# A change to a kernel

A Trainium2 kernel in Tile for eight cores. Each change is traced through the code before it is run; then its result is given, and at the end why.

## The inputs

From the reference program:

~~~python
kernel_name = 'mk_decoder_preln_d1_seqx_r4_874529'
~~~

The reference program's inputs, by name, type and shape, before any split over the cores:

~~~text
x: bfloat16 [2, 1024, 256]
ctx_1024: bfloat16 [2, 77, 256]
L0_attn_g1: bfloat16 [256]
L0_attn_Wq: bfloat16 [1024, 256]
L0_attn_Wkv: bfloat16 [128, 256]
L0_attn_Wout: bfloat16 [256, 1024]
L0_attn_g2: bfloat16 [256]
L0_xattn_W_q: bfloat16 [256, 256]
L0_xattn_b_q: bfloat16 [256]
L0_xattn_W_k: bfloat16 [256, 256]
L0_xattn_b_k: bfloat16 [256]
L0_xattn_W_v: bfloat16 [256, 256]
L0_xattn_b_v: bfloat16 [256]
L0_xattn_W_out: bfloat16 [256, 256]
L0_xattn_b_out: bfloat16 [256]
L0_ffn_w_router: bfloat16 [256, 4]
L0_ffn_w_v: bfloat16 [4, 256, 2048]
L0_ffn_w_proj: bfloat16 [4, 1024, 256]
~~~

## The kernel

This version passes the check below. Lines that stand in the diff are not repeated here, as marked.

~~~python
import math
import concourse.bass as bass
import concourse.tile as tile
from concourse import masks, mybir
A = mybir.AluOpType
AF = mybir.ActivationFunctionType
BF = mybir.dt.bfloat16
F32 = mybir.dt.float32
X = mybir.AxisListType.X
EPS = 1e-5
def bc(ap, axis, n):
    sh = list(ap.shape)
    sh[axis] = n
    return ap.broadcast_to(sh)
def input_shard_spec():
    return {"x": ("core_a", None, None), "ctx_1024": ("core_a", None, None)}
def kernel(tc, ins, outs):
    nc = tc.nc
    out = outs[0]
    pid = nc.partition_id()
    j = nc.snap(pid % 4) if hasattr(nc, "snap") else pid % 4
# ... lines 22 to 220 stand in the diff
                    n_ = 128 - lo
                    sp = big()
                    for par in range(2):
                        T.matmul(sp[:, par * 512:par * 512 + 4 * n_].rearrange("p (m q) -> p m q", m=4),
# ... lines 225 to 270 stand in the diff
                             start=(o == 0 and t == 0), stop=True, skip_group_check=True)
            k2 = c.tile([128, 2, 77], BF, name="k2")
            for o in range(2):
# ... lines 274 to 281 stand in the diff
                    pu = big()
                    for hh in range(2):
                        T.matmul(pu[:, hh * 512:hh * 512 + 308], lhsT=wx["q"][:, o, t * 128:(t + 1) * 128],
# ... lines 285 to 336 stand in the diff
                    for tt in range(2):
# ... lines 338 to 347 stand in the diff
            o2 = w.tile([128, 16, 16], BF, name="o2")
# ... lines 349 to 407 stand in the diff
            cc.remote_dma_broadcast_einops(every[:], y[:].rearrange("p a b -> p (a b)"), remote_sem=recv,
                                           repeat="R p f -> S p R f")
            cc.wait_inc(recv, 16, acquire=[every[:]])
        ov = out[:].rearrange("b (t p j) d -> p b j t d", t=2, p=128, j=4)
        for b in range(2):
            for jj in range(4):
                nc.sync.dma_start(out=ov[:, b, jj], in_=every[:, b * 4 + jj, :].rearrange("p (t d) -> p t d", t=2))
~~~

## The check

Each version is built for the chip and then run in the instruction-level simulator with its race detector on. The run must end, and the outputs must be finite and agree with the reference within bounds. A version can fail by a data race, a semaphore race, a deadlock, NaN or inf, wrong values, a read of memory that it has not written, or a refusal by the build. The simulator fills memory that was never written with NaN and refuses most reads of bytes that still belong to an earlier tile. Tile gives a tile its slot at its first write; tiles of one tag take their slots in the order in which the code first writes them, while other ready work may be reordered; a deadlock over slots is found when the kernel is built. The race detector takes semaphore waits and drains, with what follows from them, as order. Queue order serves between TensorE's matmuls and transposes, except in the row-tile case below; on another engine it does not order a compute instruction's write after an earlier compute instruction's read, whatever the distance. It also counts as data races, when nothing orders them, two engines on one PSUM bank and 32-partition quadrant, reads included; two matmuls from different row tiles of one tiling mode into one bank and quadrant; and two Pool instructions in which different Q7 cores both read or both write the same 16 partitions, the cores being counted from each operand's start partition. A wait on an engine's compute instruction covers its earlier compute instructions. Most reads of SBUF or PSUM bytes last written under another tensor's name are refused, padding included.

## Change 1, to the kernel above

~~~diff
--- before.py
+++ after.py
@@ -22,199 +22,217 @@
     x, ctx = ins["x"], ins["ctx_1024"]
     V, S, G, T = nc.vector, nc.scalar, nc.gpsimd, nc.tensor
     with tc.sbuf_pool(name="c", bufs=1) as c, tc.sbuf_pool(name="w", bufs=2) as w, \
-            tc.psum_pool(name="ps", bufs=2) as ps:
-        def big(name="S", dt=F32):
-            return ps.tile([128, 1024 if dt == F32 else 2048], dt, name=name, tag="S")
-        def misc(dt=F32, name="misc"):
-            return ps.tile([128, 512 if dt == F32 else 1024], dt, name=name, tag="misc")
-        def acc(dt=F32, name="acc"):
-            return ps.tile([128, 512], dt, name=name, tag="acc")
+            tc.psum_pool(name="ps", bufs=4) as ps:
+        def big(dt=F32):
+            return ps.tile([128, 1024 if dt == F32 else 2048], dt, name="S", tag="S")
+        S.preload_act_table_set("natural_log_exp_and_others")
         xo = c.tile([128, 2, 256], BF, name="xo")
         xk = c.tile([128, 8, 256], BF, name="xk")
         wq = c.tile([128, 8, 256], BF, name="wq")
         wkv = c.tile([128, 256], BF, name="wkv")
         xs = x[0].rearrange("(i j) d -> j i d", j=4)
-        nc.sync.dma_start(out=xo[:], in_=xs[bass.ds(j, 1)].rearrange("j (t p) d -> p (j t) d", p=128))
-        nc.sync.dma_start(out=xk[:], in_=x[0].rearrange("(k p) d -> p k d", p=128))
-        nc.sync.dma_start(out=wkv[:], in_=ins["L0_attn_Wkv"][:, :])
-        nc.sync.dma_start(out=wq[:], in_=ins["L0_attn_Wq"][:].rearrange("(m p) d -> p m d", p=128))
+        xsj = xs[bass.ds(j, 1)].rearrange("j (t p) d -> p (j t) d", p=128)
+        xkv = x[0].rearrange("(k p) d -> p k d", p=128)
+        sy = nc.sync
+        nc.scalar.dma_start(out=wkv[:], in_=ins["L0_attn_Wkv"][:, :])
+        wqv = ins["L0_attn_Wq"][:].rearrange("(m p) d -> p m d", p=128)
+        nc.scalar.dma_start(out=wq[:], in_=wqv)
+        sy.dma_start(out=xk[:, 0:4, :], in_=xkv[:, 0:4, :])
+        sy.dma_start(out=xo[:], in_=xsj)
         g1 = c.tile([128, 2], BF, name="g1")
-        nc.sync.dma_start(out=g1[:], in_=ins["L0_attn_g1"][:].rearrange("(t p) -> p t", p=128), )
+        sy.dma_start(out=g1[:], in_=ins["L0_attn_g1"][:].rearrange("(t p) -> p t", p=128), )
+        sy.dma_start(out=xk[:, 4:8, :], in_=xkv[:, 4:8, :])
         wout = c.tile([128, 2, 1024], BF, name="wout")
-        nc.sync.dma_start(out=wout[:], in_=ins["L0_attn_Wout"][:].rearrange("(t p) d -> p t d", p=128))
+        sy.dma_start(out=wout[:], in_=ins["L0_attn_Wout"][:].rearrange("(t p) d -> p t d", p=128))
+        cx = c.tile([77, 256], BF, name="cx")
+        sy.dma_start(out=cx[:], in_=ctx[0])
+        wx = {}
+        for n in ("k", "q", "v", "out"):
+            wx[n] = c.tile([128, 2, 256], BF, name="wx" + n)
+            sy.dma_start(out=wx[n][:], in_=ins["L0_xattn_W_" + n][:].rearrange("(t p) d -> p t d", p=128))
+        bq = c.tile([128, 2], BF, name="bq")
+        sy.dma_start(out=bq[:], in_=ins["L0_xattn_b_q"][:].rearrange("(t p) -> p t", p=128))
+        bk = c.tile([128, 2], BF, name="bk")
+        sy.dma_start(out=bk[:], in_=ins["L0_xattn_b_k"][:].rearrange("(t p) -> p t", p=128))
+        bvb = c.tile([77, 256], BF, name="bvb")
+        sy.dma_start(out=bvb[:], in_=bc(ins["L0_xattn_b_v"][:].unsqueeze(0), 0, 77))
         g2b = c.tile([128, 256], BF, name="g2b")
-        nc.sync.dma_start(out=g2b[:], in_=bc(ins["L0_attn_g2"][:].unsqueeze(0), 0, 128))
-        cx = c.tile([77, 256], BF, name="cx")
-        nc.scalar.dma_start(out=cx[:], in_=ctx[0])
-        wx = {}
-        for n in ("q", "k", "v", "out"):
-            wx[n] = c.tile([128, 2, 256], BF, name="wx" + n)
-            nc.scalar.dma_start(out=wx[n][:], in_=ins["L0_xattn_W_" + n][:].rearrange("(t p) d -> p t d", p=128))
-        bq = c.tile([128, 2], BF, name="bq")
-        nc.scalar.dma_start(out=bq[:], in_=ins["L0_xattn_b_q"][:].rearrange("(t p) -> p t", p=128))
-        bk = c.tile([128, 2], BF, name="bk")
-        nc.scalar.dma_start(out=bk[:], in_=ins["L0_xattn_b_k"][:].rearrange("(t p) -> p t", p=128))
-        bvb = c.tile([77, 256], BF, name="bvb")
-        nc.scalar.dma_start(out=bvb[:], in_=bc(ins["L0_xattn_b_v"][:].unsqueeze(0), 0, 77))
+        sy.dma_start(out=g2b[:], in_=bc(ins["L0_attn_g2"][:].unsqueeze(0), 0, 128))
         bob = c.tile([128, 256], BF, name="bob")
-        nc.scalar.dma_start(out=bob[:], in_=bc(ins["L0_xattn_b_out"][:].unsqueeze(0), 0, 128))
+        sy.dma_start(out=bob[:], in_=bc(ins["L0_xattn_b_out"][:].unsqueeze(0), 0, 128))
         wr = c.tile([128, 2, 4], BF, name="wr")
-        nc.scalar.dma_start(out=wr[:], in_=ins["L0_ffn_w_router"][:].rearrange("(t p) e -> p t e", p=128))
+        sy.dma_start(out=wr[:], in_=ins["L0_ffn_w_router"][:].rearrange("(t p) e -> p t e", p=128))
         wv, wp = [], []
         for e in range(4):
             t_ = c.tile([128, 2, 2048], BF, name=f"wv{e}")
-            nc.sync.dma_start(out=t_[:], in_=ins["L0_ffn_w_v"][e].rearrange("(t p) h -> p t h", p=128))
+            sy.dma_start(out=t_[:], in_=ins["L0_ffn_w_v"][e].rearrange("(t p) h -> p t h", p=128))
             wv.append(t_)
             t_ = c.tile([128, 8, 256], BF, name=f"wp{e}")
-            nc.sync.dma_start(out=t_[:], in_=ins["L0_ffn_w_proj"][e].rearrange("(t p) h -> p t h", p=128))
+            sy.dma_start(out=t_[:], in_=ins["L0_ffn_w_proj"][e].rearrange("(t p) h -> p t h", p=128))
             wp.append(t_)
         ident = c.tile([128, 128], BF, name="ident")
         masks.make_identity(nc, ident[:])
         jt = c.tile([128, 32], F32, name="jt")
-        nc.gpsimd.iota(jt[:], pattern=[[4, 32]], base=0, channel_multiplier=-1,
-                       allow_small_or_imprecise_dtypes=True)
+        G.iota(jt[:], pattern=[[4, 32]], base=0, channel_multiplier=-1, allow_small_or_imprecise_dtypes=True)
+        epsb = c.tile([128, 1], F32, name="epsb")
+        G.memset(epsb[:], EPS)
+        eps2 = c.tile([128, 1], F32, name="eps2")
+        G.memset(eps2[:], EPS * EPS)
+        mhalf = c.tile([128, 1], F32, name="mhalf")
+        G.memset(mhalf[:], -0.5)
         sel = c.tile([128, 2], BF, name="sel")
         G.memset(sel[:], 0.0)
         G.memset(sel[0:64, 0:1], 1.0)
         G.memset(sel[64:128, 1:2], 1.0)
+        E16 = c.tile([16, 1024], BF, name="E16")
+        V.memset(E16[:], 1.0)
+        G.affine_select(out=E16[:], in_=E16[:], pattern=[[1, 1024]], compare_op=A.is_ge, fill=0.0, base=0, channel_multiplier=-64)
+        G.affine_select(out=E16[:], in_=E16[:], pattern=[[-1, 1024]], compare_op=A.is_ge, fill=0.0, base=63, channel_multiplier=64)
         bm = c.tile([128, 8], BF, name="bm")
         G.memset(bm[:], 1.0)
         G.affine_select(out=bm[:], in_=bm[:], pattern=[[-16, 8]], compare_op=A.is_ge, fill=0.0, base=0, channel_multiplier=1)
         G.affine_select(out=bm[:], in_=bm[:], pattern=[[16, 8]], compare_op=A.is_ge, fill=0.0, base=15, channel_multiplier=-1)
-        E16 = c.tile([16, 1024], BF, name="E16")
-        G.memset(E16[:], 1.0)
-        G.affine_select(out=E16[:], in_=E16[:], pattern=[[1, 1024]], compare_op=A.is_ge, fill=0.0, base=0, channel_multiplier=-64)
-        G.affine_select(out=E16[:], in_=E16[:], pattern=[[-1, 1024]], compare_op=A.is_ge, fill=0.0, base=63, channel_multiplier=64)
         iota4 = c.tile([128, 4], F32, name="iota4")
         G.iota(iota4[:], pattern=[[1, 4]], base=0, channel_multiplier=0, allow_small_or_imprecise_dtypes=True)
-        epsb = c.tile([128, 1], F32, name="epsb")
-        G.memset(epsb[:], EPS)
-        eps2 = c.tile([128, 1], F32, name="eps2")
-        G.memset(eps2[:], EPS * EPS)
-        jcol_i = c.tile([128, 1], mybir.dt.int32, name="jcol_i")
-        jcol = c.tile([128, 1], F32, name="jcol")
+        vaug = c.tile([128, 8, 65], BF, name="vaug")
+        V.memset(vaug[:], 1.0)
         mask = c.tile([128, 32], BF, name="mask")
         thr = c.tile([128, 4, 32], F32, name="thr")
         for jj in range(4):
             V.tensor_scalar(thr[:, jj, :], jt[:], float(jj), 0.0, A.add, A.is_ge)
         V.tensor_copy(mask[:], thr[:, bass.ds(j, 1), :].rearrange("p a b -> p (a b)"))
-        def stats(src_, mv, n=128):
+        ptiles = {}
+        for d in range(4):
+            ptiles[d] = [c.tile([128, 8, 128], BF, name=f"P{d}_{b}") for b in range(4 if d == 0 else 2)]
+            for t_ in ptiles[d]:
+                if d:
+                    V.memset(t_[:, :, 0:32 * d], 0.0)
+        lg = []
+        for t in range(2):
+            t_ = c.tile([128, 8], F32, name=f"lg{t}")
+            V.memset(t_[:], -3.0e38)
+            lg.append(t_)
+        def stats(src_, mv):
             st = w.tile([128, 6], F32, name="st", bufs=4)
-            V.bn_stats(st[:n], src_)
-            V.bn_aggr(mv, st[:n])
-        def rstd(dst, var, k=1.0, bias=epsb, n=128):
-            S.activation(dst, var, AF.Ln, bias=bias[:n], scale=k)
+            V.bn_stats(st[:], src_)
+            V.bn_aggr(mv, st[:])
+        def rstd_act(dst, var, k=1.0, bias=epsb):
+            S.activation(dst, var, AF.Ln, bias=bias[:], scale=k)
             S.activation(dst, dst, AF.Exp, scale=-0.5)
+        def rstd(dst, var):
+            ve = w.tile([128, 1], F32, name="ve")
+            V.tensor_scalar(ve[:], var, EPS, None, A.add)
+            G.tensor_tensor(dst, ve[:], mhalf[:], A.pow)
+        def cp(eng, d, s_):
+            if eng is S:
+                S.copy(d, s_)
+            else:
+                eng.tensor_copy(d, s_)
+        def transp(dst, blocks, eng):
+            for b0 in range(0, len(blocks), 8):
+                bl = blocks[b0:b0 + 8]
+                pt = big(BF)
+                for n_, (b, k) in enumerate(bl):
+                    T.transpose(pt[:, n_ * 128:n_ * 128 + k], b, ident[:k, :k])
+                cp(eng, dst[:, b0 * 128:(b0 + len(bl)) * 128], pt[:, :len(bl) * 128])
         mv = c.tile([128, 10, 2], F32, name="mv")
         rx = c.tile([128, 10], F32, name="rx")
+        g1f = c.tile([128, 2], F32, name="g1f")
         xnT = c.tile([128, 2, 1024], BF, name="xnT")
         xoT = c.tile([128, 2, 256], BF, name="xoT")
+        wkvT = c.tile([128, 2, 128], BF, name="wkvT")
+        wqT = c.tile([128, 2, 1024], BF, name="wqT")
+        khT = c.tile([128, 1024], BF, name="khT")
+        qh = c.tile([128, 8, 256], BF, name="qh")
+        woutT = c.tile([128, 8, 256], BF, name="woutT")
         def src(i):
             return xo[:, i, :] if i < 2 else xk[:, i - 2, :]
-        for grp in ((0, 1), (2, 3, 4, 5), (6, 7, 8, 9)):
+        def ln_group(grp):
+            lo, hi = grp[0], grp[-1] + 1
             for i in grp:
                 stats(src(i), mv[:, i, :])
-            lo, hi = grp[0], grp[-1] + 1
-            rstd(rx[:, lo:hi], mv[:, lo:hi, 1], 1.0 + EPS, eps2)
-            pt = big(dt=BF)
+            rstd_act(rx[:, lo:hi], mv[:, lo:hi, 1], 1.0 + EPS, eps2)
+            pt = big(BF)
             for n_, i in enumerate(grp):
-                xn = w.tile([128, 256], BF, name="xn", bufs=3)
+                xn = w.tile([128, 256], BF, name="xn", bufs=4)
                 V.tensor_scalar(xn[:], src(i), mv[:, i, 0:1], rx[:, i:i + 1], A.subtract, A.mult)
                 for t in range(2):
                     o = (t * len(grp) + n_) * 128
                     T.transpose(pt[:, o:o + 128], xn[:, t * 128:(t + 1) * 128], ident[:])
             for t in range(2):
                 n_ = len(grp) * 128
-                d = xoT[:, t, :] if lo == 0 else xnT[:, t, (lo - 2) * 128:(hi - 2) * 128]
-                V.tensor_scalar(d, pt[:, t * n_:(t + 1) * n_], g1[:, t:t + 1], None, A.mult)
-        def transp(dst, blocks, eng=None):
-            for b0 in range(0, len(blocks), 8):
-                bl = blocks[b0:b0 + 8]
-                pt = misc(BF)
-                for n_, (b, k) in enumerate(bl):
-                    T.transpose(pt[:, n_ * 128:n_ * 128 + k], b, ident[:k, :k])
-                nc.any.tensor_copy(dst[:, b0 * 128:(b0 + len(bl)) * 128], pt[:, :len(bl) * 128])
-        wkvT = c.tile([128, 2, 128], BF, name="wkvT")
-        transp(wkvT[:].rearrange("p a b -> p (a b)"), [(wkv[:, t * 128:(t + 1) * 128], 128) for t in range(2)])
-        wqT = c.tile([128, 2, 1024], BF, name="wqT")
-        transp(wqT[:].rearrange("p a b -> p (a b)"),
-               [(wq[:, m, t * 128:(t + 1) * 128], 128) for t in range(2) for m in range(8)])
-        khT = c.tile([128, 1024], BF, name="khT")
-        vaug = c.tile([128, 8, 65], BF, name="vaug")
-        G.memset(vaug[:], 1.0)
-        for grp in range(2):
-            pk = acc()
+                d = xoT[:, t, lo * 128:hi * 128] if lo < 2 else xnT[:, t, (lo - 2) * 128:(hi - 2) * 128]
+                S.activation(d, pt[:, t * n_:(t + 1) * n_], AF.Copy, scale=g1f[:, t:t + 1])
+        def kv_group(grp):
+            pk = big()
             for n_ in range(4):
                 kb = grp * 4 + n_
                 for t in range(2):
                     T.matmul(pk[:, n_ * 128:(n_ + 1) * 128], lhsT=xnT[:, t, kb * 128:(kb + 1) * 128], rhs=wkvT[:, t, :],
                              start=(n_ == 0 and t == 0), stop=True, skip_group_check=True)
-            pkv = pk[:].rearrange("p (n two d) -> p n two d", n=4, two=2)
+            pkv = pk[:, 0:512].rearrange("p (n two d) -> p n two d", n=4, two=2)
             sq = w.tile([128, 4, 64], F32, name="sq")
             S.activation(sq[:], pkv[:, :, 0, :], AF.Square)
             ss = w.tile([128, 4], F32, name="ss")
             V.tensor_reduce(ss[:], sq[:], X, A.add)
             V.tensor_scalar(ss[:], ss[:], 1e-24, None, A.max)
             S.activation(ss[:], ss[:], AF.Ln)
-            S.activation(ss[:], ss[:], AF.Exp, scale=-0.5)
-            V.tensor_scalar(ss[:], ss[:], 4.0, None, A.mult)
+            S.activation(ss[:], ss[:], AF.Exp, scale=-0.5, bias=ln4[:])
             kh = w.tile([128, 4, 2, 64], BF, name="kh")
             for dup in range(2):
                 V.tensor_tensor(kh[:, :, dup, :], pkv[:, :, 0, :], bc(ss[:].unsqueeze(2), 2, 64), A.mult)
-            V.tensor_copy(vaug[:, grp * 4:grp * 4 + 4, 0:64], pkv[:, :, 1, :])
-            transp(khT[:, grp * 512:(grp + 1) * 512], [(kh[:, n_].rearrange("p a b -> p (a b)"), 128) for n_ in range(4)])
-        qh = c.tile([128, 8, 256], BF, name="qh")
-        qraw = c.tile([128, 8, 256], BF, name="qraw")
-        ssq = misc()
-        for mm in range(0, 8, 4):
+            S.copy(vaug[:, grp * 4:grp * 4 + 4, 0:64], pkv[:, :, 1, :])
+            transp(khT[:, grp * 512:(grp + 1) * 512],
+                   [(kh[:, n_].rearrange("p a b -> p (a b)"), 128) for n_ in range(4)], S)
+        def q_tile(t):
             pq = big()
-            for n_ in range(4):
-                m = mm + n_
-                for t in range(2):
-                    T.matmul(pq[:, n_ * 256:(n_ + 1) * 256], lhsT=wqT[:, t, m * 128:(m + 1) * 128], rhs=xoT[:, t, :],
-                             start=(t == 0 and n_ % 2 == 0), stop=True, skip_group_check=True)
-            qr = qraw[:, mm:mm + 4, :].rearrange("p a b -> p (a b)")
-            V.tensor_copy(qr, pq[:])
-            sq2 = w.tile([128, 4, 256], BF, name="sq2")
+            for m in range(8):
+                for tt in range(2):
+                    T.matmul(pq[:, m * 128:(m + 1) * 128], lhsT=wqT[:, tt, m * 128:(m + 1) * 128],
+                             rhs=xoT[:, tt, t * 128:(t + 1) * 128],
+                             start=(tt == 0 and m % 4 == 0), stop=True, skip_group_check=True)
+            sq2 = w.tile([128, 8, 128], BF, name="sq2")
             S.activation(sq2[:].rearrange("p a b -> p (a b)"), pq[:], AF.Square)
-            for n_ in range(4):
-                for t in range(2):
-                    T.matmul(ssq[:, t * 16 + (mm + n_) * 2:t * 16 + (mm + n_) * 2 + 2], lhsT=sq2[:, n_, t * 128:(t + 1) * 128],
-                             rhs=sel[:], start=(mm == 0 and n_ == 0 and t == 0), stop=True, skip_group_check=True)
-        rq = c.tile([128, 32], F32, name="rq")
-        rqb = c.tile([128, 32], BF, name="rqb")
-        V.tensor_scalar(rq[:], ssq[:, 0:32], 1e-24 / 256.0, None, A.max)
-        S.activation(rq[:], rq[:], AF.Ln)
-        S.activation(rq[:], rq[:], AF.Exp, scale=-0.5)
-        V.tensor_scalar(rqb[:], rq[:], 4.0, None, A.mult)
-        rT = c.tile([16, 256], BF, name="rT")
-        prt = misc(BF)
-        for t in range(2):
-            T.transpose(prt[0:16, t * 128:(t + 1) * 128], rqb[:, t * 16:(t + 1) * 16], ident[:])
-        V.tensor_copy(rT[:], prt[0:16, 0:256])
-        for t in range(2):
+            qr = w.tile([128, 8, 128], BF, name="qr")
+            V.tensor_copy(qr[:].rearrange("p a b -> p (a b)"), pq[:])
+            ssq = big()
+            for m in range(8):
+                T.matmul(ssq[:, 2 * m:2 * m + 2], lhsT=sq2[:, m, :], rhs=sel[:], start=(m == 0), stop=True,
+                         skip_group_check=True)
+            rq = w.tile([128, 16], F32, name="rq")
+            V.tensor_scalar(rq[:], ssq[:, 0:16], 1e-24 / 256.0, None, A.max)
+            S.activation(rq[:], rq[:], AF.Ln)
+            rqb = w.tile([128, 16], BF, name="rqb")
+            S.activation(rqb[:], rq[:], AF.Exp, scale=-0.5, bias=ln4[:])
+            prt = big(BF)
+            T.transpose(prt[0:16, 0:128], rqb[:], ident[:])
+            rT = w.tile([16, 128], BF, name="rT")
+            V.tensor_copy(rT[:], prt[0:16, 0:128])
             pr = big()
             for m in range(8):
                 T.matmul(pr[:, m * 128:(m + 1) * 128], lhsT=E16[:, m * 128:(m + 1) * 128],
-                         rhs=rT[:, t * 128:(t + 1) * 128], start=(m % 4 == 0), stop=True, skip_group_check=True)
-            V.tensor_tensor(qh[:, :, t * 128:(t + 1) * 128], pr[:].rearrange("p (m q) -> p m q", m=8),
-                            qraw[:, :, t * 128:(t + 1) * 128], A.mult)
-        woutT = c.tile([128, 8, 256], BF, name="woutT")
-        transp_blocks = [(wout[:, t, kt * 128:(kt + 1) * 128], 128) for kt in range(8) for t in range(2)]
-        transp(woutT[:].rearrange("p a b -> p (a b)"), transp_blocks)
-        ptiles = {}
-        for d in range(4):
-            ptiles[d] = [c.tile([128, 8, 128], BF, name=f"P{d}_{b}") for b in range(3 if d == 0 else 1)]
-            for t_ in ptiles[d]:
-                if d:
-                    G.memset(t_[:], 0.0)
-        cnt = [0]
-        ao = []
+                         rhs=rT[:], start=(m % 4 == 0), stop=True, skip_group_check=True)
+            for mh in range(2):
+                V.tensor_tensor(qh[:, mh * 4:mh * 4 + 4, t * 128:(t + 1) * 128],
+                                pr[:, mh * 512:(mh + 1) * 512].rearrange("p (m q) -> p m q", m=4),
+                                qr[:, mh * 4:mh * 4 + 4, :], A.mult)
+        ln4 = c.tile([128, 1], F32, name="ln4")
+        G.memset(ln4[:], math.log(4.0))
+        V.tensor_copy(g1f[:], g1[:])
+        transp(wkvT[:].rearrange("p a b -> p (a b)"), [(wkv[:, t * 128:(t + 1) * 128], 128) for t in range(2)], S)
+        ln_group((2, 3, 4, 5))
+        ln_group((0,))
+        transp(wqT[:].rearrange("p a b -> p (a b)"),
+               [(wq[:, m, t * 128:(t + 1) * 128], 128) for t in range(2) for m in range(8)], S)
+        kv_group(0)
+        q_tile(0)
+        cnt = {0: 0, 1: 0, 2: 0, 3: 0}
         def attention(t):
             on = c.tile([128, 16, 64], BF, name=f"on{t}")
             for mh in range(2):
-                pv = [acc() for _ in range(2)]
-                kbs = list(range(4 * t + 4))[::-1]
+                pv = big()
+                kbs = list(range(4 * t + 4))
+                kbs = kbs[4 * t:] + kbs[:4 * t]
                 for kb in kbs:
                     d = max(kb - 4 * t, 0)
                     lo = 32 * d
@@ -225,46 +243,48 @@
                                  lhsT=khT[par * 64:par * 64 + 64, kb * 128:(kb + 1) * 128],
                                  rhs=qh[par * 64:par * 64 + 64, mh * 4:mh * 4 + 4, t * 128 + lo:t * 128 + 128],
                                  start=True, stop=True)
-                    if d:
-                        P = ptiles[d][0]
-                    else:
-                        P = ptiles[0][cnt[0] % 3]
-                        cnt[0] += 1
-                    Pv = P[:].rearrange("p (m a) q -> p a m q", a=2)
-                    for par in range(2):
-                        S.activation(Pv[:, par, :, lo:128],
-                                     sp[:, par * 512:par * 512 + 4 * n_].rearrange("p (m q) -> p m q", m=4), AF.Exp)
+                    P = ptiles[d][cnt[d] % len(ptiles[d])]
+                    cnt[d] += 1
+                    Pv = P[:].rearrange("p (a m) q -> p a m q", a=2)
+                    S.activation(P[:, :, lo:128], sp[:].rearrange("p (a f) -> p a f", a=2)[:, :, 0:4 * n_], AF.Exp) \
+                        if d == 0 else \
+                        S.activation(P[:, :, lo:128], sp[:, 0:1024].rearrange("p (a f) -> p a f", a=2)[:, :, 0:4 * n_]
+                                     .rearrange("p a (m q) -> p a m q", m=4), AF.Exp)
                     if kb >= 4 * t:
-                        G.tensor_tensor(P[:, :, lo:lo + 32], P[:, :, lo:lo + 32],
-                                        bc(mask[:].unsqueeze(1), 1, 8), A.mult)
-                    for h in range(8):
-                        T.matmul(pv[h // 4][:, (h % 4) * 65:(h % 4) * 65 + 65], lhsT=P[:, h, :], rhs=vaug[:, kb, :],
-                                 start=(kb == kbs[0] and h % 4 == 0), stop=(kb == kbs[-1]), skip_group_check=True)
-                for g in range(2):
-                    pvv = pv[g][:, 0:260].rearrange("p (h d) -> p h d", h=4)
-                    rl = w.tile([128, 4], F32, name="rl")
-                    V.reciprocal(rl[:], pvv[:, :, 64])
-                    h0 = mh * 8 + g * 4
-                    V.tensor_tensor(on[:, h0:h0 + 4, :], pvv[:, :, 0:64], bc(rl[:].unsqueeze(2), 2, 64), A.mult)
+                        G.tensor_tensor(P[:, :, lo:lo + 32], P[:, :, lo:lo + 32], bc(mask[:].unsqueeze(1), 1, 8), A.mult)
+                    for s_ in range(8):
+                        o = (s_ // 4) * 512 + (s_ % 4) * 65
+                        T.matmul(pv[:, o:o + 65], lhsT=P[:, s_, :], rhs=vaug[:, kb, :],
+                                 start=(kb == kbs[0] and s_ % 4 == 0), stop=(kb == kbs[-1]), skip_group_check=True)
+                pvv = pv[:].rearrange("p (a f) -> p a f", a=2)[:, :, 0:260].rearrange("p a (m d) -> p a m d", m=4)
+                rl = w.tile([128, 2, 4], F32, name="rl")
+                V.reciprocal(rl[:], pvv[:, :, :, 64])
+                onv = on[:].rearrange("p (m a) d -> p a m d", a=2)
+                for par in range(2):
+                    V.tensor_tensor(onv[:, par, mh * 4:mh * 4 + 4, :], pvv[:, par, :, 0:64],
+                                    bc(rl[:, par].unsqueeze(2), 2, 64), A.mult)
+            return on
+        def outproj(on):
             oT = w.tile([128, 8, 128], BF, name="oT")
-            transp(oT[:].rearrange("p a b -> p (a b)"),
-                   [(on[:, 2 * m:2 * m + 2, :].rearrange("p a b -> p (a b)"), 128) for m in range(8)])
-            po = acc()
+            for mh in range(2):
+                transp(oT[:, mh * 4:mh * 4 + 4, :].rearrange("p a b -> p (a b)"),
+                       [(on[:, 2 * m:2 * m + 2, :].rearrange("p a b -> p (a b)"), 128) for m in range(mh * 4, mh * 4 + 4)], V)
+            po = big()
             for m in range(8):
                 T.matmul(po[:, 0:256], lhsT=oT[:, m, :], rhs=woutT[:, m, :], start=(m == 0), stop=(m == 7))
             return po
         def xprep():
             ctxT = c.tile([128, 2, 77], BF, name="ctxT")
-            pt = misc(BF)
+            pt = big(BF)
             for t in range(2):
                 T.transpose(pt[:, t * 128:t * 128 + 77], cx[:, t * 128:(t + 1) * 128], ident[:77, :77])
-            V.tensor_copy(ctxT[:], pt[:].rearrange("p (t k) -> p t k", k=128)[:, 0:2, 0:77])
+            V.tensor_copy(ctxT[:], pt[:, 0:256].rearrange("p (t k) -> p t k", k=128)[:, :, 0:77])
             wT = {}
             for n in ("k", "v", "out"):
                 wT[n] = c.tile([128, 2, 256], BF, name="wT" + n)
                 transp(wT[n][:].rearrange("p a b -> p (a b)"),
-                       [(wx[n][:, o, t * 128:(t + 1) * 128], 128) for t in range(2) for o in range(2)])
-            pk = misc()
+                       [(wx[n][:, o, t * 128:(t + 1) * 128], 128) for t in range(2) for o in range(2)], V)
+            pk = big()
             for o in range(2):
                 for t in range(2):
                     T.matmul(pk[:, o * 77:(o + 1) * 77], lhsT=wT["k"][:, t, o * 128:(o + 1) * 128], rhs=ctxT[:, t, :],
@@ -274,8 +294,7 @@
                 V.tensor_scalar(k2[:, o, :], pk[:, o * 77:(o + 1) * 77], bk[:, o:o + 1], None, A.add)
             kz = c.tile([128, 2, 8, 77], BF, name="kz")
             for o in range(2):
-                G.tensor_tensor(kz[:, o], bc(k2[:, o, :].unsqueeze(1), 1, 8),
-                                bc(bm[:].unsqueeze(2), 2, 77), A.mult)
+                G.tensor_tensor(kz[:, o], bc(k2[:, o, :].unsqueeze(1), 1, 8), bc(bm[:].unsqueeze(2), 2, 77), A.mult)
             U = c.tile([128, 2, 16, 77], BF, name="U")
             for t in range(2):
                 for o in range(2):
@@ -285,52 +304,51 @@
                                  rhs=kz[:, o, hh * 4:hh * 4 + 4, :].rearrange("p a b -> p (a b)"), start=True, stop=True)
                     V.tensor_copy(U[:, t, o * 8:o * 8 + 8, :].rearrange("p (a b) k -> p a (b k)", a=2),
                                   pu[:].rearrange("p (a f) -> p a f", a=2)[:, :, 0:308])
-            pc = misc()
+            pc = big()
             for h in range(16):
                 o = h // 8
                 T.matmul(pc[0:77, h:h + 1], lhsT=kz[:, o, h % 8, :], rhs=bq[:, o:o + 1], start=(h == 0), stop=True,
                          skip_group_check=True)
             ec = c.tile([77, 16], F32, name="ec")
             S.activation(ec[:], pc[0:77, 0:16], AF.Exp, scale=0.25)
-            pv = misc()
+            pv = big()
             for t in range(2):
                 T.matmul(pv[0:77, 0:256], lhsT=ctxT[:, t, :], rhs=wT["v"][:, t, :], start=(t == 0), stop=(t == 1))
             v2 = w.tile([77, 256], F32, name="v2")
             V.tensor_tensor(v2[:], pv[0:77, 0:256], bvb[:], A.add)
             v2a = c.tile([77, 16, 17], BF, name="v2a")
-            V.tensor_tensor(v2a[:, :, 0:16], v2[:].rearrange("p (h d) -> p h d", d=16),
-                            bc(ec[:].unsqueeze(2), 2, 16), A.mult)
-            V.tensor_copy(v2a[:, :, 16], ec[:])
+            G.tensor_tensor(v2a[:, :, 0:16], v2[:].rearrange("p (h d) -> p h d", d=16), bc(ec[:].unsqueeze(2), 2, 16), A.mult)
+            G.tensor_copy(v2a[:, :, 16], ec[:])
             return U, v2a, wT["out"]
-        def ln_T(xsrc, dst):
+        def ln_T(xsrc, dst, eng):
             mvv = w.tile([128, 2], F32, name="mvv")
             stats(xsrc, mvv[:])
             r = w.tile([128, 1], F32, name="rr")
             rstd(r[:], mvv[:, 1:2])
             xn = w.tile([128, 256], BF, name="xn2")
             V.tensor_scalar(xn[:], xsrc, mvv[:, 0:1], r[:], A.subtract, A.mult)
-            pt = misc(BF)
+            pt = big(BF)
             for t in range(2):
                 T.transpose(pt[:, t * 128:(t + 1) * 128], xn[:, t * 128:(t + 1) * 128], ident[:])
-            V.tensor_copy(dst, pt[:, 0:256].rearrange("p (t q) -> p t q", t=2))
+            cp(eng, dst, pt[:, 0:256].rearrange("p (t q) -> p t q", t=2))
             return xn
-        U, v2a, woxT = xprep()
         x2 = c.tile([128, 2, 256], F32, name="x2")
         xeT = c.tile([128, 2, 4, 256], BF, name="xeT")
         def chain(t, po):
             mvv = w.tile([128, 2], F32, name="mvv")
             stats(po[:, 0:256], mvv[:])
+            t1 = w.tile([128, 256], F32, name="t1")
+            V.scalar_tensor_tensor(t1[:], po[:, 0:256], mvv[:, 0:1], g2b[:], A.subtract, A.mult)
             r = w.tile([128, 1], F32, name="rr")
             rstd(r[:], mvv[:, 1:2])
-            t1 = w.tile([128, 256], F32, name="t1")
-            V.scalar_tensor_tensor(t1[:], po[:, 0:256], mvv[:, 0:1], g2b[:], A.subtract, A.mult)
             x1 = w.tile([128, 256], F32, name="x1")
             V.scalar_tensor_tensor(x1[:], t1[:], r[:], xo[:, t, :], A.mult, A.add)
             x1b = w.tile([128, 256], F32, name="x1b")
             G.tensor_tensor(x1b[:], x1[:], bob[:], A.add)
             xnT2 = w.tile([128, 2, 128], BF, name="xnT2")
-            ln_T(x1[:], xnT2[:])
+            ln_T(x1[:], xnT2[:], V)
             P2 = w.tile([77, 16, 128], BF, name="P2")
+            pv = big()
             for o in range(2):
                 sp = big()
                 for h in range(8):
@@ -338,10 +356,9 @@
                         T.matmul(sp[0:77, h * 128:(h + 1) * 128], lhsT=U[:, tt, o * 8 + h, :], rhs=xnT2[:, tt, :],
                                  start=(h % 4 == 0 and tt == 0), stop=True, skip_group_check=True)
                 S.activation(P2[:, o * 8:o * 8 + 8, :].rearrange("p a b -> p (a b)"), sp[0:77, :], AF.Exp, scale=0.25)
-            pv = acc()
-            for h in range(16):
-                T.matmul(pv[:, h * 17:(h + 1) * 17], lhsT=P2[:, h, :], rhs=v2a[:, h, :], start=(h == 0), stop=True,
-                         skip_group_check=True)
+                for h in range(o * 8, o * 8 + 8):
+                    T.matmul(pv[:, h * 17:(h + 1) * 17], lhsT=P2[:, h, :], rhs=v2a[:, h, :], start=(h == 0), stop=True,
+                             skip_group_check=True)
             pvv = pv[:, 0:272].rearrange("p (h d) -> p h d", d=17)
             rl = w.tile([128, 16], F32, name="rl2")
             V.reciprocal(rl[:], pvv[:, :, 16])
@@ -349,59 +366,70 @@
             V.tensor_tensor(o2[:], pvv[:, :, 0:16], bc(rl[:].unsqueeze(2), 2, 16), A.mult)
             o2T = w.tile([128, 2, 128], BF, name="o2T")
             transp(o2T[:].rearrange("p a b -> p (a b)"),
-                   [(o2[:, 8 * q:8 * q + 8, :].rearrange("p a b -> p (a b)"), 128) for q in range(2)])
-            px = acc()
+                   [(o2[:, 8 * q:8 * q + 8, :].rearrange("p a b -> p (a b)"), 128) for q in range(2)], V)
+            px = big()
             for q in range(2):
                 T.matmul(px[:, 0:256], lhsT=o2T[:, q, :], rhs=woxT[:, q, :], start=(q == 0), stop=(q == 1))
             V.tensor_tensor(x2[:, t, :], px[:, 0:256], x1b[:], A.add)
             xnT3 = w.tile([128, 2, 128], BF, name="xnT3")
-            xn3 = ln_T(x2[:, t, :], xnT3[:])
-            pl = misc()
+            xn3 = ln_T(x2[:, t, :], xnT3[:], V)
+            pl = big()
             for tt in range(2):
                 T.matmul(pl[:, 0:4], lhsT=xnT3[:, tt, :], rhs=wr[:, tt, :], start=(tt == 0), stop=(tt == 1))
-            lg = w.tile([128, 8], F32, name="lg")
-            V.memset(lg[:], -3.0e38)
-            V.tensor_copy(lg[:, 0:4], pl[:, 0:4])
+            V.tensor_copy(lg[t][:, 0:4], pl[:, 0:4])
             mx = w.tile([128, 8], F32, name="mx")
-            V.max(mx[:], lg[:])
+            V.max(mx[:], lg[t][:])
             ix = w.tile([128, 8], mybir.dt.uint32, name="ix")
-            V.max_index(ix[:], mx[:], lg[:])
+            V.max_index(ix[:], mx[:], lg[t][:])
             ixf = w.tile([128, 1], F32, name="ixf")
             V.tensor_copy(ixf[:], ix[:, 0:1])
             oh = w.tile([128, 4], F32, name="oh")
             V.tensor_scalar(oh[:], iota4[:], ixf[:], None, A.is_equal)
             D = w.tile([128, 4, 128], BF, name="D")
             V.tensor_tensor(D[:], bc(ident[:].unsqueeze(1), 1, 4), bc(oh[:].unsqueeze(2), 2, 128), A.mult)
+            pm = big()
             for tt in range(2):
-                pm = misc()
-                T.matmul(pm[:], lhsT=xn3[:, tt * 128:(tt + 1) * 128], rhs=D[:].rearrange("p a b -> p (a b)"),
-                         start=True, stop=True)
-                nc.any.tensor_copy(xeT[:, tt, :, t * 128:(t + 1) * 128], pm[:].rearrange("p (e q) -> p e q", e=4))
-        for t in range(2):
-            po = attention(t)
-            chain(t, po)
-        py = [acc() for _ in range(2)]
-        for e in range(4):
-            hT = w.tile([128, 8, 256], BF, name="hT")
-            for u in range(4):
-                pg = big()
-                for half in range(2):
-                    for n_ in range(2):
-                        col = half * 1024 + (u * 2 + n_) * 128
-                        for tt in range(2):
-                            T.matmul(pg[:, half * 512 + n_ * 256:half * 512 + (n_ + 1) * 256],
-                                     lhsT=wv[e][:, tt, col:col + 128], rhs=xeT[:, tt, e, :],
-                                     start=(n_ == 0 and tt == 0), stop=True, skip_group_check=True)
-                sg = w.tile([128, 512], BF, name="sg")
-                S.activation(sg[:], pg[:, 0:512], AF.Silu)
-                V.tensor_tensor(hT[:, u * 2:u * 2 + 2, :].rearrange("p a b -> p (a b)"), pg[:, 512:1024], sg[:], A.mult)
-            for t in range(2):
+                T.matmul(pm[:, tt * 512:(tt + 1) * 512], lhsT=xn3[:, tt * 128:(tt + 1) * 128],
+                         rhs=D[:].rearrange("p a b -> p (a b)"), start=True, stop=True)
+            for tt in range(2):
+                cp((V, S)[tt], xeT[:, tt, :, t * 128:(t + 1) * 128],
+                   pm[:, tt * 512:(tt + 1) * 512].rearrange("p (e q) -> p e q", e=4))
+        y = c.tile([128, 2, 256], BF, name="y")
+        def moe(t):
+            tok = slice(t * 128, (t + 1) * 128)
+            for e in range(4):
+                hT = w.tile([128, 8, 128], BF, name="hT")
+                for u in range(2):
+                    pg = big()
+                    for half in range(2):
+                        for n_ in range(4):
+                            col = half * 1024 + (u * 4 + n_) * 128
+                            for tt in range(2):
+                                T.matmul(pg[:, half * 512 + n_ * 128:half * 512 + (n_ + 1) * 128],
+                                         lhsT=wv[e][:, tt, col:col + 128], rhs=xeT[:, tt, e, tok],
+                                         start=(n_ == 0 and tt == 0), stop=True, skip_group_check=True)
+                    th = w.tile([128, 512], BF, name="th")
+                    S.activation(th[:], pg[:, 0:512], AF.Tanh, scale=0.5)
+                    sg = w.tile([128, 512], BF, name="sg")
+                    V.scalar_tensor_tensor(sg[:], th[:], 1.0, pg[:, 0:512], A.add, A.mult)
+                    V.tensor_tensor(hT[:, u * 4:u * 4 + 4, :].rearrange("p a b -> p (a b)"), pg[:, 512:1024], sg[:], A.mult)
+                py = big()
                 for k in range(8):
-                    T.matmul(py[t][:, 0:256], lhsT=hT[:, k, t * 128:(t + 1) * 128], rhs=wp[e][:, k, :],
-                             start=(e == 0 and k == 0), stop=(e == 3 and k == 7))
-        y = c.tile([128, 2, 256], BF, name="y")
-        for t in range(2):
-            V.tensor_tensor(y[:, t, :], py[t][:, 0:256], x2[:, t, :], A.add)
+                    T.matmul(py[:, 0:256], lhsT=hT[:, k, :], rhs=wp[e][:, k, :], start=(k == 0), stop=(k == 7))
+                V.scalar_tensor_tensor(y[:, t, :] if e == 3 else x2[:, t, :], py[:, 0:256], 0.5, x2[:, t, :], A.mult, A.add)
+        on = attention(0)
+        U, v2a, woxT = xprep()
+        transp(woutT[:].rearrange("p a b -> p (a b)"),
+               [(wout[:, t, kt * 128:(kt + 1) * 128], 128) for kt in range(8) for t in range(2)], V)
+        ln_group((1,))
+        ln_group((6, 7, 8, 9))
+        kv_group(1)
+        q_tile(1)
+        chain(0, outproj(on))
+        on = attention(1)
+        chain(1, outproj(on))
+        moe(0)
+        moe(1)
         every = c.tile([128, 8, 512], BF, name="every")
         with tc.collective(replica_groups=[list(range(8))], shared_outs=[every[:]], sems=1) as cc:
             (recv,) = cc.sems
~~~

### Trace

**Step 1. Hunks in order.**
- Setup: `ps` goes from `bufs=2` with tags S, misc, acc to `bufs=4` with only tag S. Loads move between queues and `xk` loads in halves. New constants are `mhalf`, `ln4`, `g1f`; `lg` becomes persistent, and `ptiles` grows to 4/2/2/2 with partial memsets.
- LN, K/V and Q preparation become `ln_group`, `kv_group`, `q_tile`. `rstd` now uses a Pool `A.pow`.
- Attention: one two-bank `pv`, parity-major `P`, one exp per key block, rotated key order.
- `xprep` and `chain`: every PSUM tile comes from `big()`; the P2·v2a matmuls move inside the `o` loop.
- MoE: one token tile at a time, Silu through Tanh, sums kept in `x2`.
- The final call order changes. The broadcast is untouched.

**Step 2. PSUM space.** `[128, 1024]` F32 is 4096 bytes, two banks; bf16 `2048` is the same. Four slots make 16384 bytes, exactly the eight banks. No `misc(` or `acc(` call survives in the printed lines.

**Step 3. Can the single tag deadlock?** In `attention`, `pv = big()` comes before the loop, but its first write follows the first `sp`. The order is sp0, pv, sp1, sp2, and so on. `pv` holds one slot while three rotate, each freed by its exp. That exp needs a `P` buffer, freed by earlier PV matmuls, whose `pv` already has a slot. After the last block the reciprocal and two multiplies free `pv`.

In `chain`, the order is po, LN transpose, sp(o=0), pv, sp(o=1), o2 transpose, px, LN transpose, pl, pm. `po` is released by `stats` and `t1` before anything later depends on it. At the widest, pv and one score tile are live. In `kv_group`, `pk` is read by Square, two kh multiplies and `S.copy`, none needing the later transpose slot. `moe` uses pg, pg, py in turn. No cycle forms.

**Step 4. SBUF tags.** `xn` has four buffers for groups of at most four. `mvv` and `rr` are taken by `chain` and twice by `ln_T`; the third use reuses a slot whose readers come earlier. `xn3` is the second `xn2` of a chain and no later `xn2` is needed before the `pm` matmuls use it. `x1b` appears once per chain.

**Step 5. `ln_group` indices.** For (2,3,4,5), the transposes fill columns 0 to 1023 as `(t*4+n_)*128`, and the destinations are `xnT[:, t, 0:512]`. For `(0,)`, columns 0 to 255 go to `xoT[:, t, 0:128]`; `(1,)` writes 128:256; (6..9) writes 512:1024. `g1f` is copied from `g1` before the first call. The per-partition scale operand is a form the Trainium skill gives for ACTIVATE, and bf16 reads from PSUM are legal.

**Step 6. Are data used before they exist?** `ln4` is assigned and memset before `kv_group(0)`. `attention(0)` reads key blocks 0–3, from `kv_group(0)`, and `qh` columns 0:128, from `q_tile(0)`. `attention(1)` follows `kv_group(1)` and `q_tile(1)`. `U, v2a, woxT` and `woutT` exist before the first `outproj` and `chain`.

**Step 7. `q_tile` arithmetic.** `pq` has eight blocks of 128; start falls at m=0 and m=4 with tt=0, once per bank, and the rest overwrite cleared columns, then add. `ssq` fills 16 columns. `exp(-0.5·ln(rq)+ln 4)` is the old factor 4·rq^-0.5. `E16` row 2m+p//64 broadcasts each head's factor. Both `mh` halves of `qh` are written.

**Step 8. Could `P` hold NaN?** For d=2, columns 0:64 are memset and the exp writes 64:128; both rotated buffers receive the memset. For d=0 all 128 are written. No unwritten byte reaches the matmul.

**Step 9. Head order and key order.** Parity `par` occupies sp bank `par`, so P index s_ = par·4+m. PV output goes to `(s_//4)*512+(s_%4)*65`, and `onv` uses "(m a)", giving head 2m+par, matching qh's partition halves. For t=1, kbs is [4,5,6,7,0,1,2,3]: d is 0,1,2,3,0,0,0,0, the masks fall on 4–7, start is at kb 4 and stop at kb 3. For t=0 it is [0,1,2,3].

**Step 10. Row tiles.** K=64 score matmuls use row tiles 0 and 64, but write `par*512`, different banks. A slot's next user waits for the readers of the old tile, so no cross-row pair is left unordered.

**Step 11. Exp operand shapes.** For d=0 the output is [128,8,128] and the input [128,2,512]: 1024 elements each, same order. For d=1 they are [128,8,96] and [128,2,4,96], 768 each. Element order is right. Whether the builder insists on equal shapes rather than equal counts is not shown by the printed lines. Reading two banks in one instruction is allowed by the Trainium skill's advanced-details page.

**Step 12. `rstd`.** `G.tensor_tensor(dst, ve[:], mhalf[:], A.pow)` has three [128,1] F32 SBUF operands, so Pool touches no PSUM. The value is (var+eps)^-0.5. The Trainium skill does not say whether Pool takes `pow`; the same open point holds for the name `preload_act_table_set`.

**Step 13. Pool neighbours.** The new Pool work starts at partition 0, with `v2a` made from `v2` and `ec` in SBUF. The `sel` memset at 64 is retained and ordered by dependencies after the memset of the whole `sel`. The change adds no Pool operand that starts off partition 0.

**Step 14. `chain`.** P2·v2a starts only at h=0 and the 272 columns lie in one bank; h=8..15 overwrites clear columns. `lg[t][:, 4:8]` stays at -3e38, and 0:4 is rewritten before the max. `pm` puts tt=0 and tt=1 in separate banks, each with start.

**Step 15. MoE.** Columns are half·1024+(u·4+n_)·128, covering 0..2047 over u=0,1. One start per bank is followed by accumulation. Silu(a) is 0.5·a·(1+tanh(a/2)); `sg` omits the half and the closing `0.5` restores it. `x2` takes experts 0–2 and `y` receives the sum at e=3. Each Vector instruction has one PSUM input. The two y halves are both written before the broadcast.

**Step 16. Weighing.** No wrong index, unwritten read, slot cycle or race was found. What remains is builder acceptance: the exp shapes, Pool `pow` and the preload call, all of which would be a refusal. The riskiest new access is the single exp into rotated `P`; its contents are closed by `V.memset(t_[:, :, 0:32 * d], 0.0)` and the matching element counts. The forecast is a pass, with a build refusal the main alternative.

Verdict before the run: it passes the check (chance of passing: 75 in 100).

### Result

The version passed the check.

## Why change 1 passed

A near version read memory that it had not written, or went out of bounds:

~~~text
concourse.bass_interp.WorkerFailure: Worker process crashed during simulation: 1 (exit code 1), 2 (exit code 1), 3 (exit code 1), 4 (exit code 1), 5 (exit code 1), 6 (exit code 1), 7 (exit code 1), 8 (exit code 1)
Worker 1 raised RuntimeError: Attempt to read data for sbuf tensor woutT_243 (id: 64) accessed memory that's uninitialized
(The other workers' errors are in this exception's `raised`, and on stderr.)
~~~

From that version to this one:

~~~diff
--- before.py
+++ after.py
@@ -264,4 +264,6 @@
                     V.tensor_tensor(onv[:, par, mh * 4:mh * 4 + 4, :], pvv[:, par, :, 0:64],
                                     bc(rl[:, par].unsqueeze(2), 2, 64), A.mult)
+            return on
+        def outproj(on):
             oT = w.tile([128, 8, 128], BF, name="oT")
             for mh in range(2):
@@ -416,5 +418,5 @@
                     T.matmul(py[:, 0:256], lhsT=hT[:, k, :], rhs=wp[e][:, k, :], start=(k == 0), stop=(k == 7))
                 V.scalar_tensor_tensor(y[:, t, :] if e == 3 else x2[:, t, :], py[:, 0:256], 0.5, x2[:, t, :], A.mult, A.add)
-        po = attention(0)
+        on = attention(0)
         U, v2a, woxT = xprep()
         transp(woutT[:].rearrange("p a b -> p (a b)"),
@@ -424,7 +426,7 @@
         kv_group(1)
         q_tile(1)
-        chain(0, po)
-        po = attention(1)
-        chain(1, po)
+        chain(0, outproj(on))
+        on = attention(1)
+        chain(1, outproj(on))
         moe(0)
         moe(1)
~~~

The easiest place to break was the moved preparation of `woutT`. This change takes its transposes out of the early setup and puts `transp(woutT[:]...` after `on = attention(0)` and `xprep()`. The only reader is `rhs=woutT[:, m, :]` in the output projection.

In the near version that projection still sat at the end of `attention`, so `po = attention(0)` emitted the read of `woutT` before any line had written it. The simulator stopped with "sbuf tensor woutT_243 ... accessed memory that's uninitialized".

Here `attention` ends at `return on`, and the projection is `outproj(on)`, called in `chain(0, outproj(on))`, after the transposes. Dependencies follow the order in which the code traces accesses, so the read now has a writer to wait for. That rule is borne out by the code and the message.

The other risks also hold. Four two-bank slots fill the eight PSUM banks exactly, and the build found no slot cycle. The `P` columns that the exp skips are zeroed by `V.memset(t_[:, :, 0:32 * d], 0.0)`.

On a chip. No chip run of this version is shown, and a pass in the simulator leaves that open.

The trace in hindsight. The forecast was right. Step 6 decided it: "`woutT` exist before the first `outproj`" is the order the near version lacked, though it quoted no line. Step 3 holds: its order "o2 transpose, px, LN transpose, pl, pm" is the order of first writes in `chain`, and the build found no deadlock over the four slots. Step 14's "P2·v2a starts only at h=0" holds, and 16·17 gives 272. Steps 11 and 12 left open the exp's unequal shapes, Pool `A.pow` and the preload call; the build and simulator accepted all three.

To carry over. When a change moves the preparation of a weight later in a Tile kernel, find every reader of that tile, including those inside helper functions, and check that each call which emits the read comes after the writes in program order.
